# A change to a kernel

A Trainium2 kernel in Tile for eight cores. Each change is traced through the code before it is run; then its result is given, and at the end why.

## The inputs

From the reference program:

~~~python
kernel_name = 'mk_adj_preln_d1_adj_r2_a637f5'
_drawn_inputs = setup_float32
def setup_float32(seed: int=0):
    np.random.seed(seed)
    _w = jnp.asarray
    def _rec_inputs():
        import jax
        import jax.numpy as jnp
        _gk = jax.random.key(0)
        x = -0.0005207 + 1.001 * jax.random.normal(jax.random.fold_in(_gk, 1), (4096, 256), jnp.float32)
        _a = jax.random.bernoulli(jax.random.fold_in(_gk, 2), 0.00390625, (4096, 4096))
        _af = _a.astype(jnp.float32)
        adj = _af
        return (x, adj)
    x, adj = _rec_inputs()
    def _L0_gnn_setup():
        import jax, jax.numpy as jnp
        import numpy as np
        N = 2048
        INPUT_DIM = 256
        KEY_DIM = 64
        OUT_DIM = 256
        N_HEADS = 8
        IDENTITY_BIAS = 0.01
        MASK_VAL = 1e+16
        def _xavier(key, shape, gain=np.sqrt(2.0)):
            std = gain * np.sqrt(2.0 / (shape[-2] + shape[-1]))
            return jax.random.normal(key, shape, dtype=jnp.float32) * np.float32(std)
        key = jax.random.key(0)
        kx, ka, kk, kq, kv, ko = jax.random.split(key, 6)
        node_matrix = jax.random.normal(kx, (N, INPUT_DIM), dtype=jnp.float32)
        adjacency_matrix = jax.random.bernoulli(ka, 0.01, (N, N)).astype(jnp.float32)
        Wks = _xavier(kk, (N_HEADS, INPUT_DIM, KEY_DIM))
        Wqs = _xavier(kq, (N_HEADS, INPUT_DIM, KEY_DIM))
        Wvs = _xavier(kv, (N_HEADS, INPUT_DIM, KEY_DIM))
        Wo = _xavier(ko, (N_HEADS, KEY_DIM, OUT_DIM))
        return {'node_matrix': node_matrix, 'adjacency_matrix': adjacency_matrix, 'Wks': Wks, 'Wqs': Wqs, 'Wvs': Wvs, 'Wo': Wo}
    _L0_gnn_all = _L0_gnn_setup()
    _L0_gnn_in = {k: v for k, v in _L0_gnn_all.items() if k in ('Wks', 'Wqs', 'Wvs', 'Wo')}
    del _L0_gnn_all
    return {'x': x, 'adj': adj, 'L0_gnn_Wks': _L0_gnn_in['Wks'], 'L0_gnn_Wqs': _L0_gnn_in['Wqs'], 'L0_gnn_Wvs': _L0_gnn_in['Wvs'], 'L0_gnn_Wo': _L0_gnn_in['Wo']}
def setup_float32(seed=0):
    import zlib
    import numpy as np
    out = dict(_drawn_inputs(seed))
    spreads = {}
    factors = {}
    for name, (base, spread) in spreads.items():
        noise = np.random.default_rng([zlib.crc32(name.encode()), seed]).standard_normal(out[name].shape)
        drawn = base * np.exp(spread * noise) if base else spread * noise
        out[name] = jnp.asarray(drawn.astype(out[name].dtype))
    for name, factor in factors.items():
        out[name] = (out[name] * factor).astype(out[name].dtype)
    return out
def setup_inputs():
    return {k: jnp.asarray(v).astype(jnp.bfloat16) for k, v in setup_float32(0).items()}
~~~

## The kernel

This version passes the check below.

~~~python
from contextlib import ExitStack
import concourse.bass as bass
import concourse.tile as tile
from concourse import mybir
from concourse.masks import make_identity
BF = mybir.dt.bfloat16
F32 = mybir.dt.float32
ACTF = mybir.ActivationFunctionType
ALU = mybir.AluOpType
AX = mybir.AxisListType
H, D, KD, NQ, NK = 8, 256, 64, 512, 4096
NS = 8
VW = 129
EXP001 = 1.0100501670841680
PBUFS = 9
def input_shard_spec():
    rows = (("core_a", "core_b", "hbm"), None)
    return {"x": rows, "adj": rows}
def kernel(tc, ins, outs):
    with ExitStack() as ctx:
        body(tc, ins, outs, ctx)
def body(tc, ins, outs, ctx):
    nc = tc.nc
    x, adj = ins["x"], ins["adj"]
    wk, wq, wv, wo = (ins["L0_gnn_" + n] for n in ("Wks", "Wqs", "Wvs", "Wo"))
    out = outs[0]
    groups = [list(range(8))]
    const = ctx.enter_context(tc.tile_pool(name="const", bufs=1))
    work = ctx.enter_context(tc.tile_pool(name="work", bufs=2))
    stage = ctx.enter_context(tc.tile_pool(name="stage", bufs=6))
    ppool = ctx.enter_context(tc.tile_pool(name="p", bufs=PBUFS))
    spsum = ctx.enter_context(tc.tile_pool(name="s", bufs=2, space=bass.MemoryType.PSUM))
    opsum = ctx.enter_context(tc.tile_pool(name="o", bufs=2, space=bass.MemoryType.PSUM))
    ctx.enter_context(tc.manual_schedule())
    def after(a, b, reason):
        tc.add_manual_dep(a.ins, b.ins.name,
                          mybir.DependencyInfo(mybir.DependencyClass.Sync, mybir.DependencyReason.DATA),
                          reason=reason)
    x_sb = const.tile([128, 4, D], BF, name="x_sb")
    nc.sync.dma_start(out=x_sb[:], in_=x[:, :].rearrange("(t p) d -> p t d", p=128))
    wk_sb = const.tile([128, H, 2, KD], BF, name="wk_sb")
    wq_sb = const.tile([128, H, 2, KD], BF, name="wq_sb")
    wv_sb = const.tile([128, H, 2, KD], BF, name="wv_sb")
    for w_sb, w in ((wk_sb, wk), (wv_sb, wv), (wq_sb, wq)):
        nc.sync.dma_start(out=w_sb[:].rearrange("p h c k -> p h (c k)"),
                          in_=w[:, :, :].rearrange("h (p c) k -> p h (c k)", c=2))
    adjn, adj_dma = [], []
    def load_adj(b):
        a = stage.tile([128, 4, NQ], BF, name=f"adjn{b}", tag="stage")
        adj_dma.append(nc.sync.dma_start(
            out=a[:], in_=adj[:, b * NQ:(b + 1) * NQ].rearrange("(t p) c -> p t c", p=128)))
        adjn.append(a)
    load_adj(0)
    load_adj(1)
    epst = const.tile([128, 1], F32, name="epst")
    nc.vector.memset(epst[:], 1e-5)
    warm = const.tile([128, 1], F32, name="warm")
    nc.scalar.activation(out=warm[:], in_=epst[:], func=ACTF.Sqrt)
    ident = const.tile([128, 128], BF, name="ident")
    make_identity(nc, ident[:])
    eye = const.tile([128, 128], BF, name="eye")
    nc.gpsimd.tensor_scalar(out=eye[:], in0=ident[:], scalar1=EXP001, scalar2=0.0, op0=ALU.mult, op1=ALU.add)
    onehot = const.tile([128, 16], F32, name="onehot")
    nc.gpsimd.memset(onehot[:], 0.0)
    nc.gpsimd.memset(onehot[:, 7:8], 1.0)
    mine = const.tile([128, NS], F32, name="mine")
    pid = nc.vector.partition_id()
    nc.vector.tensor_copy(out=mine[:], in_=onehot[:, bass.ds(7 - pid, NS)])
    k_loc = [const.tile([128, 512], BF, name=f"kl{g}") for g in range(4)]
    v_loc = [const.tile([128, 4, VW], BF, name=f"vl{g}") for g in range(4)]
    k_all = [const.tile([128, NS, 512], BF, name=f"ka{g}") for g in range(4)]
    v_all = [const.tile([128, NS, 4 * VW], BF, name=f"va{g}") for g in range(4)]
    for g in range(4):
        nc.gpsimd.memset(v_loc[g][:, :, 64:65], 1.0)
    stats = const.tile([128, 4, 6], F32, name="stats")
    mv = const.tile([128, 4, 2], F32, name="mv")
    rstd = const.tile([128, 4], F32, name="rstd")
    nmr = const.tile([128, 4], F32, name="nmr")
    h_sb = const.tile([128, 4, D], BF, name="h_sb")
    for t in range(4):
        nc.vector.bn_stats(out=stats[:, t], in_=x_sb[:, t])
    for t in range(4):
        nc.vector.bn_aggr(out=mv[:, t], in_=stats[:, t])
    nc.scalar.activation(out=rstd[:], in_=mv[:, :, 1], func=ACTF.Sqrt, bias=epst[:])
    nc.vector.reciprocal(out=rstd[:], in_=rstd[:])
    nc.vector.scalar_tensor_tensor(out=nmr[:], in0=mv[:, :, 0], scalar=-1.0, in1=rstd[:], op0=ALU.mult, op1=ALU.mult)
    hT = const.tile([128, 2, NQ], BF, name="hT")
    tp = spsum.tile([128, 2, NQ], BF, name="tp", tag="s")
    for t in (0, 2, 1, 3):
        if t < 2:
            nc.vector.tensor_scalar(out=h_sb[:, t], in0=x_sb[:, t], scalar1=mv[:, t, 0:1], scalar2=rstd[:, t:t + 1],
                                    op0=ALU.subtract, op1=ALU.mult)
        else:
            nc.scalar.activation(out=h_sb[:, t], in_=x_sb[:, t], func=ACTF.Identity, scale=rstd[:, t:t + 1],
                                 bias=nmr[:, t:t + 1])
        hv = h_sb[:, t].rearrange("p (d c) -> p c d", c=2)
        for c in range(2):
            nc.tensor.transpose(tp[:, c, t * 128:(t + 1) * 128], hv[:, c], ident[:])
    nc.vector.tensor_scalar_max(out=hT[:, 0], in0=tp[:, 0], scalar1=0.0)
    nc.scalar.activation(out=hT[:, 1], in_=tp[:, 1], func=ACTF.Relu)
    nc.scalar.activation(out=warm[:], in_=epst[:], func=ACTF.Exp)
    qT = const.tile([128, H, NQ], BF, name="qT")
    def copy(eng, out, in_):
        return nc.scalar.copy(out=out, in_=in_) if eng is nc.scalar else eng.tensor_copy(out=out, in_=in_)
    def k_pair(g, eng):
        ps = opsum.tile([128, 2, 256], F32, name="kps", tag="o")
        for hh in range(2):
            for c in range(2):
                for par in range(2):
                    rhs = hT[:, c].rearrange("p (j r i) -> p r j i", j=2, r=2)[:, par]
                    nc.tensor.matmul(ps[par * 64:(par + 1) * 64, hh], lhsT=wk_sb[:, 2 * g + hh, c], rhs=rhs,
                                     start=(c == 0), stop=(c == 1))
        return copy(eng, k_loc[g][:], ps[:].rearrange("p h k -> p (h k)"))
    def v_pair(g, eng):
        ps = opsum.tile([128, 4, 2, 64], F32, name="vps", tag="o")
        for l in range(4):
            for c in range(2):
                nc.tensor.matmul(ps[:, l], lhsT=hT[:, c, l * 128:(l + 1) * 128],
                                 rhs=wv_sb[:, 2 * g:2 * g + 2, c], start=(c == 0), stop=(c == 1))
        o = v_loc[g][:]
        copy(eng, o[:, :, 0:64], ps[:, :, 0])
        return copy(eng, o[:, :, 65:129], ps[:, :, 1])
    def q_head(h, eng):
        ps = opsum.tile([128, NQ], F32, name="qps", tag="o")
        for c in range(2):
            for par in range(2):
                nc.tensor.matmul(ps[par * 64:(par + 1) * 64], lhsT=wq_sb[:, h, c], rhs=hT[:, c],
                                 start=(c == 0), stop=(c == 1))
        if eng is nc.scalar:
            nc.scalar.mul(out=qT[:, h], in_=ps[:], mul=KD ** -0.5)
        else:
            nc.vector.tensor_scalar_mul(out=qT[:, h], in0=ps[:], scalar1=KD ** -0.5)
    mT = const.tile([128, 32 * NQ + NQ], BF, name="mT")
    def mask(s):
        ps = spsum.tile([128, 4, NQ], BF, name="mps", tag="s")
        for l in range(4):
            for t in range(4):
                nc.tensor.transpose(ps[:, l, t * 128:(t + 1) * 128],
                                    adjn[s][:, t, l * 128:(l + 1) * 128], ident[:])
        nc.vector.tensor_copy(out=mT[:, s * 2048:(s + 1) * 2048], in_=ps[:].rearrange("p l q -> p (l q)"))
        dg = mT[:, s * 2048:s * 2048 + 2560].rearrange("p (l q) -> p l q", l=4)[:, :, 0:128]
        nc.vector.scalar_tensor_tensor(out=dg, in0=eye[:].unsqueeze(1).broadcast_to([128, 4, 128]),
                                       scalar=mine[:, s:s + 1], in1=dg, op0=ALU.mult, op1=ALU.max)
    def send(dst, src, sem):
        n = cc.remote_dma_broadcast_einops(dst[:], src, remote_sem=cc.sems[sem], repeat="R p f -> S p R f")
        cc.wait_inc(cc.sems[sem], n, acquire=[dst[:]])
        return cc.last_trigger
    def send_k(g):
        return send(k_all[g], k_loc[g][:], g)
    def send_v(g):
        return send(v_all[g], v_loc[g][:].rearrange("p l k -> p (l k)"), 4 + g)
    wo_sb = const.tile([128, 4, D], BF, name="wo_sb")
    cctx = tc.collective(replica_groups=groups, shared_outs=[t[:] for t in k_all + v_all], sems=8)
    cc = cctx.__enter__()
    k_pair(0, nc.vector)
    t0 = send_k(0)
    v_pair(0, nc.scalar)
    send_v(0)
    for b in range(2, 8):
        load_adj(b)
        after(adj_dma[b], t0, "queue behind the first exchange")
    nc.sync.dma_start(out=wo_sb[:], in_=wo[:, :, :].rearrange("(g h) k o -> (h k) g o", h=2))
    q_head(0, nc.vector)
    q_head(1, nc.scalar)
    mask(0)
    k_pair(1, nc.scalar)
    v_pair(1, nc.scalar)
    mask(1)
    k_pair(2, nc.scalar)
    v_pair(2, nc.scalar)
    k_pair(3, nc.scalar)
    v_pair(3, nc.scalar)
    for h in range(2, H):
        q_head(h, nc.scalar if h < 4 else nc.vector)
    units = [(h, 0, 4, [[kt] for kt in range(a, min(a + 3, 32))]) for h in range(H - 1) for a in range(0, 32, 3)]
    banks = [[8 * e + 2 * i + par for i in range(4)] for e in range(4) for par in range(2)]
    units += [(H - 1, t, t + 1, banks[a:a + 3]) for t in range(4) for a in range(0, 8, 3)]
    onat = [const.tile([128, 4, 128], BF, name=f"onat{g}") for g in range(4)]
    on = [const.tile([128, NQ], BF, name=f"on{g}") for g in range(4)]
    acc = const.tile([128, 4, D], F32, name="acc")
    fin = const.tile([128, 4, D], BF, name="fin")
    o_ps, s_of, p_of = {}, {}, {}
    def qk(n):
        h, t0, t1, bk = units[n]
        g, w = h // 2, (t1 - t0) * 128
        ps = spsum.tile([128, 1536], F32, name="sps", tag="s")
        for i in range(len(bk[0])):
            for k, kts in enumerate(bk):
                s, l = divmod(kts[i], 4)
                par, j = l % 2, l // 2
                r = slice(par * 64, par * 64 + 64)
                c0 = (h % 2) * 256 + j * 128
                nc.tensor.matmul(ps[:, k * 512 + i * w:k * 512 + (i + 1) * w], lhsT=k_all[g][r, s, c0:c0 + 128],
                                 rhs=qT[r, h, t0 * 128:t1 * 128], start=True, stop=True)
        s_of[n] = ps
    def ex(n):
        m = len(units[n][3]) * 512
        p = ppool.tile([128, 1536], BF, name="pt", tag="p")
        nc.scalar.activation(out=p[:, :m], in_=s_of.pop(n)[:, :m], func=ACTF.Exp)
        p_of[n] = p
    def mul(n, eng):
        h, t0, t1, bk = units[n]
        p = p_of[n]
        if t1 - t0 == 4:
            a, m = bk[0][0], len(bk) * 512
            eng.tensor_tensor(out=p[:, :m], in0=p[:, :m], in1=mT[:, a * NQ:a * NQ + m], op=ALU.mult)
            return
        mk = mT[:, :32 * NQ].rearrange("p (e i r q) -> p e r i q", e=4, i=4, r=2)
        for k, kts in enumerate(bk):
            pf = p[:, k * 512:k * 512 + 512].rearrange("p (i q) -> p i q", i=4)
            eng.tensor_tensor(out=pf, in0=pf, in1=mk[:, kts[0] // 8, kts[0] % 2, :, t0 * 128:t1 * 128], op=ALU.mult)
    def pv(n):
        h, t0, t1, bk = units[n]
        g, w = h // 2, (t1 - t0) * 128
        first, last = bk[0][0] == 0, bk[-1][-1] == 31
        if first:
            o_ps[h, t0] = opsum.tile([128, NQ], F32, name="ops", tag="o")
        o = o_ps[h, t0]
        p = p_of.pop(n)
        mms = [(k, i, kt, t) for k, kts in enumerate(bk) for i, kt in enumerate(kts) for t in range(t1 - t0)]
        for k, i, kt, t in mms:
            s, l = divmod(kt, 4)
            c0, q0 = l * VW + (h % 2) * 64, k * 512 + i * w + t * 128
            nc.tensor.matmul(o[:, t * 65:t * 65 + 65], lhsT=p[:, q0:q0 + 128], rhs=v_all[g][:, s, c0:c0 + 65],
                             start=first and (k, i, kt, t) == mms[0], stop=last and (k, i, kt, t) == mms[-1])
        if last:
            norm(h, t0, t1)
        return last
    def norm(h, t0, t1):
        n = t1 - t0
        o = o_ps[h, t0][:, :n * 65].rearrange("p (t k) -> p t k", k=65)
        sc, vc = (64, 0) if h % 2 == 0 else (0, 1)
        rc = work.tile([128, 4], F32, name="rc")
        nc.vector.reciprocal(out=rc[:, :n], in_=o[:, :, sc])
        nc.vector.tensor_tensor(out=onat[h // 2][:, t0:t1, (h % 2) * 64:(h % 2) * 64 + 64], in0=o[:, :, vc:vc + 64],
                                in1=rc[:, :n].unsqueeze(2).broadcast_to([128, n, 64]), op=ALU.mult)
    def flip(h, t0, t1):
        g, n = h // 2, t1 - t0
        ps = o_ps[h, t0][:].bitcast(BF)
        for t in range(t0, t1):
            nc.tensor.transpose(ps[:, (t - t0) * 128:(t - t0 + 1) * 128], onat[g][:, t], ident[:])
        nc.vector.tensor_copy(out=on[g][:, t0 * 128:t1 * 128], in_=ps[:, :n * 128])
    def proj(g0, g1, t0, t1, key, base, dst):
        n = t1 - t0
        ps = o_ps[key][:].rearrange("p (t d) -> p t d", d=D)[:, 2 - n:]
        for t in range(t0, t1):
            for g in range(g0, g1):
                nc.tensor.matmul(ps[:, t - t0], lhsT=on[g][:, t * 128:(t + 1) * 128], rhs=wo_sb[:, g],
                                 start=(g == g0), stop=(g == g1 - 1))
        nc.vector.tensor_add(out=dst[:, t0:t1], in0=ps, in1=base[:, t0:t1])
    extra = {}
    def at(i, f, *a):
        extra.setdefault(i, []).append((f, a))
    for s in range(2, 8):
        at((s - 2) * 1 + 1, mask, s)
    for g in range(1, 4):
        at(11 * (g - 1) + 2, send_k, g)
        at(11 * (g - 1) + 2, send_v, g)
    N = len(units)
    im = ip = 0
    for i in range(N + 12):
        if i < N:
            if i == 0:
                qk(0)
            if i + 1 < N:
                qk(i + 1)
            ex(i)
        for f, a in extra.get(i, []):
            f(*a)
        mlag, plag = (2, 6) if i < 11 else (0, 5) if i < 22 else (0, 3)
        while im <= min(i - mlag, N - 1):
            mul(im, nc.gpsimd if im % 7 == 3 and im < N - 6 else nc.vector)
            im += 1
        while ip <= min(i - plag, N - 1):
            h, q0, q1, _ = units[ip]
            if pv(ip):
                if h == 7:
                    at(i + 1, flip, h, q0, q1)
                    at(i + 1, proj, 3, 4, q0, q1, (h, q0), acc, fin)
                elif h % 2 == 1:
                    at(i + 2, flip, h, 0, 4)
                if h == 5:
                    at(i + 4, proj, 0, 3, 0, 2, (5, 0), x_sb, acc)
                    at(i + 6, proj, 0, 3, 2, 4, (5, 0), x_sb, acc)
            ip += 1
    cctx.__exit__(None, None, None)
    every = [stage.tile([128, NS, D], BF, name=f"every{i}", tag="stage") for i in range(4)]
    ov = out[:, :].rearrange("(r t p) d -> p r t d", r=8, p=128)
    with tc.collective(replica_groups=groups, shared_outs=[e[:] for e in every], sems=4) as cc:
        for t in range(4):
            cc.remote_dma_broadcast_einops(every[t][:], fin[:, t], remote_sem=cc.sems[t], repeat="R p f -> S p R f")
        for t in range(4):
            cc.wait_inc(cc.sems[t], 16, acquire=[every[t][:]])
    for t in range(4):
        nc.sync.dma_start(out=ov[:, :, t], in_=every[t][:])
~~~

## The check

Each version is built for the chip and then run in the instruction-level simulator with its race detector on. The run must end, and the outputs must be finite and agree with the reference within bounds. A version can fail by a data race, a semaphore race, a deadlock, NaN or inf, wrong values, a read of memory that it has not written, or a refusal by the build. The simulator fills memory that was never written with NaN and refuses most reads of bytes that still belong to an earlier tile. Tile gives a tile its slot at its first write; tiles of one tag take their slots in the order in which the code first writes them, while other ready work may be reordered; a deadlock over slots is found when the kernel is built. The race detector takes semaphore waits and drains, with what follows from them, as order. Queue order serves between TensorE's matmuls and transposes, except in the row-tile case below; on another engine it does not order a compute instruction's write after an earlier compute instruction's read, whatever the distance. It also counts as data races, when nothing orders them, two engines on one PSUM bank and 32-partition quadrant, reads included; two matmuls from different row tiles of one tiling mode into one bank and quadrant; and two Pool instructions in which different Q7 cores both read or both write the same 16 partitions, the cores being counted from each operand's start partition. A wait on an engine's compute instruction covers its earlier compute instructions. Most reads of SBUF or PSUM bytes last written under another tensor's name are refused, padding included.

## Change 1, to the kernel above

~~~diff
--- before.py
+++ after.py
@@ -12,7 +12,7 @@
 NS = 8
 VW = 129
 EXP001 = 1.0100501670841680
-PBUFS = 9
+PBUFS = 8
 def input_shard_spec():
     rows = (("core_a", "core_b", "hbm"), None)
     return {"x": rows, "adj": rows}
@@ -41,34 +41,37 @@
     wk_sb = const.tile([128, H, 2, KD], BF, name="wk_sb")
     wq_sb = const.tile([128, H, 2, KD], BF, name="wq_sb")
     wv_sb = const.tile([128, H, 2, KD], BF, name="wv_sb")
-    for w_sb, w in ((wk_sb, wk), (wv_sb, wv), (wq_sb, wq)):
-        nc.sync.dma_start(out=w_sb[:].rearrange("p h c k -> p h (c k)"),
-                          in_=w[:, :, :].rearrange("h (p c) k -> p h (c k)", c=2))
+    def load_w(h0, h1):
+        for w_sb, w in ((wk_sb, wk), (wv_sb, wv), (wq_sb, wq)):
+            nc.sync.dma_start(out=w_sb[:, h0:h1].rearrange("p h c k -> p h (c k)"),
+                              in_=w[h0:h1].rearrange("h (p c) k -> p h (c k)", c=2))
+    load_w(0, 2)
     adjn, adj_dma = [], []
     def load_adj(b):
-        a = stage.tile([128, 4, NQ], BF, name=f"adjn{b}", tag="stage")
+        a = stage.tile([128, 5, NQ], BF, name=f"adjn{b}", tag="stage")
         adj_dma.append(nc.sync.dma_start(
-            out=a[:], in_=adj[:, b * NQ:(b + 1) * NQ].rearrange("(t p) c -> p t c", p=128)))
+            out=a[:, 0:4], in_=adj[:, b * NQ:(b + 1) * NQ].rearrange("(t p) c -> p t c", p=128)))
         adjn.append(a)
-    load_adj(0)
-    load_adj(1)
+    for b in range(3):
+        load_adj(b)
     epst = const.tile([128, 1], F32, name="epst")
     nc.vector.memset(epst[:], 1e-5)
     warm = const.tile([128, 1], F32, name="warm")
     nc.scalar.activation(out=warm[:], in_=epst[:], func=ACTF.Sqrt)
     ident = const.tile([128, 128], BF, name="ident")
     make_identity(nc, ident[:])
-    eye = const.tile([128, 128], BF, name="eye")
-    nc.gpsimd.tensor_scalar(out=eye[:], in0=ident[:], scalar1=EXP001, scalar2=0.0, op0=ALU.mult, op1=ALU.add)
     onehot = const.tile([128, 16], F32, name="onehot")
     nc.gpsimd.memset(onehot[:], 0.0)
     nc.gpsimd.memset(onehot[:, 7:8], 1.0)
     mine = const.tile([128, NS], F32, name="mine")
-    pid = nc.vector.partition_id()
-    nc.vector.tensor_copy(out=mine[:], in_=onehot[:, bass.ds(7 - pid, NS)])
+    pid = nc.gpsimd.partition_id()
+    nc.gpsimd.tensor_copy(out=mine[:], in_=onehot[:, bass.ds(7 - pid, NS)])
+    mineg = const.tile([128, NS], F32, name="mineg")
+    nc.gpsimd.tensor_scalar(out=mineg[:], in0=mine[:], scalar1=-1.0, scalar2=0.0, op0=ALU.mult, op1=ALU.add)
     k_loc = [const.tile([128, 512], BF, name=f"kl{g}") for g in range(4)]
     v_loc = [const.tile([128, 4, VW], BF, name=f"vl{g}") for g in range(4)]
-    k_all = [const.tile([128, NS, 512], BF, name=f"ka{g}") for g in range(4)]
+    k_all = [const.tile([128, NS, 512], BF, name=f"ka{g}") for g in range(1, 4)]
+    k_head = [const.tile([128, NS, 256], BF, name=f"kh{h}") for h in range(2)]
     v_all = [const.tile([128, NS, 4 * VW], BF, name=f"va{g}") for g in range(4)]
     for g in range(4):
         nc.gpsimd.memset(v_loc[g][:, :, 64:65], 1.0)
@@ -86,8 +89,8 @@
     nc.vector.scalar_tensor_tensor(out=nmr[:], in0=mv[:, :, 0], scalar=-1.0, in1=rstd[:], op0=ALU.mult, op1=ALU.mult)
     hT = const.tile([128, 2, NQ], BF, name="hT")
     tp = spsum.tile([128, 2, NQ], BF, name="tp", tag="s")
-    for t in (0, 2, 1, 3):
-        if t < 2:
+    for t in (0, 3, 1, 2):
+        if t < 3:
             nc.vector.tensor_scalar(out=h_sb[:, t], in0=x_sb[:, t], scalar1=mv[:, t, 0:1], scalar2=rstd[:, t:t + 1],
                                     op0=ALU.subtract, op1=ALU.mult)
         else:
@@ -110,7 +113,11 @@
                     rhs = hT[:, c].rearrange("p (j r i) -> p r j i", j=2, r=2)[:, par]
                     nc.tensor.matmul(ps[par * 64:(par + 1) * 64, hh], lhsT=wk_sb[:, 2 * g + hh, c], rhs=rhs,
                                      start=(c == 0), stop=(c == 1))
-        return copy(eng, k_loc[g][:], ps[:].rearrange("p h k -> p (h k)"))
+        if g == 0:
+            copy(nc.vector, k_loc[0][:, 0:256], ps[:, 0])
+            copy(nc.scalar, k_loc[0][:, 256:512], ps[:, 1])
+        else:
+            copy(eng, k_loc[g][:], ps[:].rearrange("p h k -> p (h k)"))
     def v_pair(g, eng):
         ps = opsum.tile([128, 4, 2, 64], F32, name="vps", tag="o")
         for l in range(4):
@@ -131,47 +138,55 @@
         else:
             nc.vector.tensor_scalar_mul(out=qT[:, h], in0=ps[:], scalar1=KD ** -0.5)
     mT = const.tile([128, 32 * NQ + NQ], BF, name="mT")
-    def mask(s):
-        ps = spsum.tile([128, 4, NQ], BF, name="mps", tag="s")
-        for l in range(4):
+    def diag(s):
+        dm = work.tile([128, 128], BF, name="dm")
+        nd = work.tile([128, 128], BF, name="nd")
+        nc.gpsimd.tensor_scalar(out=dm[:], in0=ident[:], scalar1=mine[:, s:s + 1], scalar2=EXP001,
+                                op0=ALU.mult, op1=ALU.mult)
+        nc.gpsimd.tensor_scalar(out=nd[:], in0=ident[:], scalar1=mineg[:, s:s + 1], scalar2=1.0,
+                                op0=ALU.mult, op1=ALU.add)
+        v = dgv(adjn[s])
+        for c, op in ((nd, ALU.mult), (dm, ALU.add)):
+            nc.gpsimd.tensor_tensor(out=v, in0=v, in1=c[:].unsqueeze(1).broadcast_to([128, 4, 128]), op=op)
+    def dgv(a):
+        return a[:, 0:5].rearrange("p t c -> p (t c)")[:, 0:2560].rearrange("p (t c) -> p t c", t=4)[:, :, 0:128]
+    def mask(s, half):
+        ps = opsum.tile([128, 2, NQ], BF, name="mps", tag="o")
+        for l in range(2):
             for t in range(4):
-                nc.tensor.transpose(ps[:, l, t * 128:(t + 1) * 128],
-                                    adjn[s][:, t, l * 128:(l + 1) * 128], ident[:])
-        nc.vector.tensor_copy(out=mT[:, s * 2048:(s + 1) * 2048], in_=ps[:].rearrange("p l q -> p (l q)"))
-        dg = mT[:, s * 2048:s * 2048 + 2560].rearrange("p (l q) -> p l q", l=4)[:, :, 0:128]
-        nc.vector.scalar_tensor_tensor(out=dg, in0=eye[:].unsqueeze(1).broadcast_to([128, 4, 128]),
-                                       scalar=mine[:, s:s + 1], in1=dg, op0=ALU.mult, op1=ALU.max)
+                k0 = (2 * half + l) * 128
+                nc.tensor.transpose(ps[:, l, t * 128:(t + 1) * 128], adjn[s][:, t, k0:k0 + 128], ident[:])
+        o = s * 2048 + half * 1024
+        nc.vector.tensor_copy(out=mT[:, o:o + 1024], in_=ps[:].rearrange("p l q -> p (l q)"))
     def send(dst, src, sem):
         n = cc.remote_dma_broadcast_einops(dst[:], src, remote_sem=cc.sems[sem], repeat="R p f -> S p R f")
         cc.wait_inc(cc.sems[sem], n, acquire=[dst[:]])
         return cc.last_trigger
     def send_k(g):
-        return send(k_all[g], k_loc[g][:], g)
+        return send(k_all[g - 1], k_loc[g][:], g)
     def send_v(g):
         return send(v_all[g], v_loc[g][:].rearrange("p l k -> p (l k)"), 4 + g)
+    def send_kh(h):
+        return send(k_head[h], k_loc[0][:, h * 256:(h + 1) * 256], 8 * h)
     wo_sb = const.tile([128, 4, D], BF, name="wo_sb")
-    cctx = tc.collective(replica_groups=groups, shared_outs=[t[:] for t in k_all + v_all], sems=8)
+    cctx = tc.collective(replica_groups=groups, shared_outs=[t[:] for t in k_head + k_all + v_all], sems=9)
     cc = cctx.__enter__()
-    k_pair(0, nc.vector)
-    t0 = send_k(0)
+    diag(0)
+    diag(1)
+    k_pair(0, None)
+    t0 = send_kh(0)
     v_pair(0, nc.scalar)
+    diag(2)
     send_v(0)
-    for b in range(2, 8):
+    for b in range(3, 8):
         load_adj(b)
         after(adj_dma[b], t0, "queue behind the first exchange")
+    load_w(2, 8)
     nc.sync.dma_start(out=wo_sb[:], in_=wo[:, :, :].rearrange("(g h) k o -> (h k) g o", h=2))
     q_head(0, nc.vector)
-    q_head(1, nc.scalar)
-    mask(0)
-    k_pair(1, nc.scalar)
-    v_pair(1, nc.scalar)
-    mask(1)
-    k_pair(2, nc.scalar)
-    v_pair(2, nc.scalar)
-    k_pair(3, nc.scalar)
-    v_pair(3, nc.scalar)
-    for h in range(2, H):
-        q_head(h, nc.scalar if h < 4 else nc.vector)
+    for s in range(2):
+        mask(s, 0)
+        mask(s, 1)
     units = [(h, 0, 4, [[kt] for kt in range(a, min(a + 3, 32))]) for h in range(H - 1) for a in range(0, 32, 3)]
     banks = [[8 * e + 2 * i + par for i in range(4)] for e in range(4) for par in range(2)]
     units += [(H - 1, t, t + 1, banks[a:a + 3]) for t in range(4) for a in range(0, 8, 3)]
@@ -180,6 +195,11 @@
     acc = const.tile([128, 4, D], F32, name="acc")
     fin = const.tile([128, 4, D], BF, name="fin")
     o_ps, s_of, p_of = {}, {}, {}
+    def kt_of(h, r, s, j):
+        if h < 2:
+            return k_head[h][r, s, j * 128:j * 128 + 128]
+        c0 = (h % 2) * 256 + j * 128
+        return k_all[h // 2 - 1][r, s, c0:c0 + 128]
     def qk(n):
         h, t0, t1, bk = units[n]
         g, w = h // 2, (t1 - t0) * 128
@@ -189,8 +209,7 @@
                 s, l = divmod(kts[i], 4)
                 par, j = l % 2, l // 2
                 r = slice(par * 64, par * 64 + 64)
-                c0 = (h % 2) * 256 + j * 128
-                nc.tensor.matmul(ps[:, k * 512 + i * w:k * 512 + (i + 1) * w], lhsT=k_all[g][r, s, c0:c0 + 128],
+                nc.tensor.matmul(ps[:, k * 512 + i * w:k * 512 + (i + 1) * w], lhsT=kt_of(h, r, s, j),
                                  rhs=qT[r, h, t0 * 128:t1 * 128], start=True, stop=True)
         s_of[n] = ps
     def ex(n):
@@ -251,11 +270,18 @@
     extra = {}
     def at(i, f, *a):
         extra.setdefault(i, []).append((f, a))
-    for s in range(2, 8):
-        at((s - 2) * 1 + 1, mask, s)
-    for g in range(1, 4):
-        at(11 * (g - 1) + 2, send_k, g)
-        at(11 * (g - 1) + 2, send_v, g)
+    for i in range(12):
+        at(i + 1, mask, 2 + i // 2, i % 2)
+    for i in range(3, 8):
+        at(i - 2, diag, i)
+    at(5, send_kh, 1)
+    for i, g in ((9, 1), (24, 2), (44, 3)):
+        at(i, k_pair, g, nc.vector)
+        at(i + 1, v_pair, g, nc.vector)
+        at(i + 2, send_k, g)
+        at(i + 2, send_v, g)
+    for i, h in ((6, 1), (18, 2), (28, 3), (39, 4), (50, 5), (61, 6), (72, 7)):
+        at(i, q_head, h, nc.vector)
     N = len(units)
     im = ip = 0
     for i in range(N + 12):
@@ -267,7 +293,14 @@
             ex(i)
         for f, a in extra.get(i, []):
             f(*a)
-        mlag, plag = (2, 6) if i < 11 else (0, 5) if i < 22 else (0, 3)
+        if i < 14:
+            mlag, plag = 3, 7
+        elif i < 30:
+            mlag, plag = 1, 5
+        elif i < N - 12:
+            mlag, plag = 0, 3
+        else:
+            mlag, plag = 0, 1
         while im <= min(i - mlag, N - 1):
             mul(im, nc.gpsimd if im % 7 == 3 and im < N - 6 else nc.vector)
             im += 1
~~~

### Trace

1. Hunks in order.
- PBUFS 9 to 8 (tag "p").
- Weight loads become `load_w(h0, h1)`, with (0, 2) first and (2, 8) later.
- Stage tiles grow to 5 x 512, still six slots; three adjacency blocks load early.
- `eye` goes; `mine` moves to Pool; `mineg` is new.
- `k_all` loses group 0, and `k_head` (two tiles of 8 x 256) takes its place.
- The LayerNorm order and engine split change.
- `k_pair(0)` is evacuated by two engines.
- `mask` splits into `diag` on Pool and half masks in tag "o" (PSUM, two slots).
- Semaphores go from 8 to 9.
- K, V and Q projections move into the loop, and the lags change.

2. Weights. Heads 0 and 1 come from `load_w(0, 2)`. Before the second load, only `k_pair(0)`, `v_pair(0)`, `q_head(0)` and later `q_head(1)` are needed, and all stay inside heads 0..1. `k_pair(1)` at i=9 needs heads 2 and 3, which `load_w(2, 8)` writes earlier in the code. That load sits behind `load_adj(7)` on the sync queue. Blocks 6 and 7 need the slots of blocks 0 and 1, freed by `mask(0, .)` and `mask(1, .)`, which run before the loop and need neither the late weights nor the wo load. No cycle.

3. SBUF space. Const is about 145.2 kB, dominated by mT 33792, v_all 33024, k_all 24576 and k_head 8192. Work is about 1.1 kB, stage 6 x 5120 = 30720 and p 8 x 3072 = 24576. The sum is near 201.6 kB, against the usable 208 KiB (212992 bytes) that the Trainium skill gives on its SBUF page. Over 10 kB remains. `every` needs 4096 bytes and fits a 5120-byte slot.

4. Does `dgv` touch the unwritten fifth row? The view cuts 2560 elements into four rows of 640 and keeps 0:128. Starts are 0, 640, 1280 and 1920; the last element is 2047, the end of row 3. Row t starts at t*512 + t*128, so it is the diagonal block of query tile t. The unwritten row only shapes the pattern.

5. Diagonal values. For the own block, `mineg` is -1, so nd = 1 - ident and the diagonal becomes 0; then dm adds EXP001 rounded to bf16. The old code took max(adj, the same bf16 value) with adj 0 or 1, which is that value. For other blocks nd is 1 and dm is 0. The results agree. Pool operands are all SBUF and start at partition 0, so every core keeps its own 16 partitions. `mine`, `mineg` and `ident` are written before `diag(0)`.

6. Are diags before masks, and masks before muls? `diag(0..2)` precede the loop, and `mask(2, 0)` is at i=1. `diag(3)` is at 1 and `mask(3, 0)` at 3; `diag(7)` is at 5 and `mask(7, 0)` at 11. With mlag 3, mul(0) is at 3 and needs s=0. mul(8) at 11 needs kt 24..26, that is s=6, whose second half comes at 10. mul(10) at 13 needs kt 30 and 31, from `mask(7, 1)` at 12. Extras run before muls in an iteration, so each byte of mT has its writer first.

7. `k_pair(0)`: `copy(nc.vector, ..., ps[:, 0])` and `copy(nc.scalar, ..., ps[:, 1])`. The tile is 2 x 256 fp32 = 2048 bytes, one bank. Two engines reading one bank is a collision by the Trainium skill's PSUM page, reads included. It would be a race if nothing ordered them; but both go through one Tile tensor, and Tile serializes a same-bank pair of two engines within a tensor. That closes it.

8. Semaphores. `send_kh` uses 8*h, so 0 and 8; `send_k` uses 1..3; `send_v` uses 4..7. Nine indices, each used once, and sems=9. `shared_outs` lists k_head, k_all and v_all. `kt_of` for h<2 reads `k_head[h][r, s, j*128 ...]`, matching the source half `h * 256`; for h=2 it takes `k_all[0]`, filled by `send_k(1)` into `k_all[g - 1]`.

9. Timing of the late projections. qk(11) at i=10 follows `send_kh(1)` at 5 and `q_head(1)` at 6. qk(22) at 21 follows `send_k(1)` at 11 and q 2 at 18. qk(33) at 32: q 3 at 28. qk(44) at 43: k at 26, q 4 at 39. qk(55) at 54: q 5 at 50. qk(66) at 65: k at 46, q 6 at 61. qk(77) at 76: q 7 at 72. All are written first.

10. p slots. With plag 7, ex(i) writes tile i while pv(i-8) was issued at i-1. Live tiles are i-7..i, eight for eight slots. Tight but sufficient; later lags are smaller. In the tail (i >= 77) mul(i) and pv(i-1) keep their order.

11. PSUM space and slots of tag "o". Each tile is one bank: two for "o", plus 2 x 3 for "s", eight in all. From i=7 an accumulator holds one slot, and masks and projections take turns in the other. i=9 and 10 carry a mask and a projection each; both release by their own copies.

12. When are both slots held? Head 1's last unit 21 is pv'd at i=26 (plag 5), so its flip goes to 28. At i=27 pv(22) opens head 2's accumulator. At i=28 `extra` holds `q_head(3)`, registered beforehand, then the flip. So qps wants a slot while both are held, and the release of head 1's bank comes from a flip later in the code. Likewise at i=72: head 5 ends at 68, its projections are at 72 and 74, head 6's accumulator is open from 69, and `q_head(7)` comes first.

13. Is this a cycle? In strict TensorE code order the Q matmul would wait for a transpose queued behind it. By the stated slot rule only first writes of one tag keep code order, while other ready work may be reordered. The flip and `proj` write into an existing accumulator, `o_ps[...]`, take no new slot, and depend on finished norm work, not on q_head. They can go ahead, free the bank, and then qps is placed. The other arrivals are roomy: at 50 the flip of 48 has gone, and at 61 only head 5's tile is open. What `tc.manual_schedule()` adds to that rule is not printed, so a risk remains.

14. Tail. Head 7 opens its t=0 bank at i=78 and finishes at 80; flip and proj run at 81 before pv(80) opens the next. Two slots suffice. The last pv is at 89, its flip at 90, inside N+12 = 101. `acc` is complete by 74.

15. LayerNorm order (0, 3, 1, 2) covers all four tiles. t=3 on ScalarE has rstd and nmr. No reader of `eye` is left. The sliced `w[h0:h1]` is an ordinary partial index.

16. Weighing. Values, semaphores, space and first writes all close. The riskiest new access is the qps tile at i=28 and i=72, asked for while both "o" slots are held; it is closed by the reordering of ready work, with `flip` using `o_ps[h, t0][:].bitcast(BF)`. A slot deadlock is the main alternative. The forecast is a pass.

Verdict before the run: it passes the check (chance of passing: 64 in 100).

### Result

The version deadlocked.

~~~text
concourse.bass_interp.DeadlockException: Deadlock detected!
Tile qps_1014 (needed by I-1015, InstMatmult from kernel.py::134) is waiting for a slot of tag 'o' of pool 'o' (bufs=2); all of that tag's slots are held by ops_756, ops_995.
If the tiles on a line above must be live at the same time, raise bufs= for their tag or give some of them another tag.
Core 0, ins I-1016, InstMatmult from kernel.py::134 deadlocked waiting for instruction I-1015, InstMatmult from kernel.py::134 to start in instruction I-1016
Core 0, ins I-1017, InstMatmult from kernel.py::134 deadlocked waiting for instruction I-1016, InstMatmult from kernel.py::134 to start in instruction I-1017
Core 0, ins I-1019, InstTensorScalarPtr from kernel.py::139 deadlocked waiting for instruction I-1017, InstMatmult from kernel.py::134 to complete in instruction I-1019
Core 0, ins I-1019, InstTensorScalarPtr from kernel.py::139 deadlocked waiting for instruction I-1018, InstMatmult from kernel.py::134 to complete in instruction I-1019
Core 0, ins I-1020, InstMatmult from kernel.py::260 deadlocked waiting for instruction I-1018, InstMatmult from kernel.py::134 to start in instruction I-1020
Core 0, ins I-1021, InstMatmult from kernel.py::260 deadlocked waiting for instruction I-1020, InstMatmult from kernel.py::260 to start in instruction I-1021
Core 0, ins I-1022, InstMatmult from kernel.py::260 deadlocked waiting for instruction I-1021, InstMatmult
~~~

## Trying a fix

Step 12 found this: `qps_1014` at line 134 is `q_head(3)` at i=28, `ops_756` and `ops_995` are heads 1 and 2, and line 260 is the queued flip. Both projections, also i=72, must request slots outside the double hold.

~~~diff
--- before.py
+++ after.py
@@ -281,5 +281,5 @@
         at(i + 2, send_k, g)
         at(i + 2, send_v, g)
-    for i, h in ((6, 1), (18, 2), (28, 3), (39, 4), (50, 5), (61, 6), (72, 7)):
+    for i, h in ((6, 1), (18, 2), (29, 3), (39, 4), (50, 5), (61, 6), (67, 7)):
         at(i, q_head, h, nc.vector)
     N = len(units)
~~~

At 29 the flip of 28 has freed head 1's bank; at 67 only head 5's accumulator is open, since head 6 opens at 69. Both projections still precede their readers, qk(33) at 32 and qk(77) at 76. No space or semaphore count changes. Other requests for tag o find at most one accumulator open. What remains is a fault later than the deadlock that it hid, such as the two-engine copy of `k_pair(0)`; a pass is expected. Chance of passing: 87 in 100.

The patched version passed the check.

The run confirms that the deadlock is gone and that no other fault shows in the check; the patched version was not run on a chip. The patch cures the fault by moving two requests, adding no wait or slot. It gives up no part of the change: `q_head(3)` is only issued one iteration later and `q_head(7)` five earlier. The two moves ran together, so neither is proven alone, and i=72 was never reached unpatched.

## Why change 1 failed

Under `tc.manual_schedule()` TensorE keeps its code order, as the message's chain of starts bears out, and `bufs=2` sets the slot limit. A request on TensorE that finds both slots held must therefore not precede all the work on that engine that could free one of them. Before the change every `k_pair`, `v_pair` and `q_head` ran ahead of the loop, and the masks inside it used tag "s", so only accumulators took "o" slots there.

On a chip. The build stops while the instructions are being ordered, so no program exists and nothing reaches a chip.

The trace in hindsight. Step 12 found the place and the counts. Step 13 then excused them: "They can go ahead, free the bank, and then qps is placed." It took "other ready work may be reordered" to cover transposes queued on TensorE behind the blocked Q matmul.

The printed line `ctx.enter_context(tc.manual_schedule())` stood against that. Step 13 named it as unexplained and left a risk; step 16 gave the reordering as the closing reason and forecast a pass.

Step 12's second place, i=72, is sound by the same count. Head 5's slot would stay held there until the projection at 74, behind the Q matmul in code order (not run). The patched version avoids it by issuing `q_head(7)` at 67, before head 6's accumulator opens.

To carry over. When work that takes a slot is moved under `tc.manual_schedule()`, count the slots of its tag live at each call. If all are held, and every release needs, directly or through another engine, work that the code issues after the call on the same engine, it is a deadlock; do not count on reordering.
